# A change to a kernel

A Trainium2 kernel in raw Bass. Each change is traced through the code before it is run; then its result is given, and at the end why.

## The inputs

The reference program's inputs, by name, type and shape:

~~~text
L0_attn_x: float32 [8, 512, 128]
L0_attn_Wq: float32 [1024, 128]
L0_attn_Wk: float32 [1024, 128]
L0_attn_Wv: float32 [1024, 128]
L0_attn_Wo: float32 [128, 1024]
L0_attn_bo: float32 [128]
L0_attn_q_scale: float32 [16, 1, 64]
L0_attn_k_scale: float32 [16, 1, 64]
L0_ffn_proj_w: float32 [8, 128]
L0_ffn_proj_b: float32 [8]
L0_ffn_expert_bias: float32 [8]
L0_ffn_fc1_w: float32 [8, 256, 128]
L0_ffn_fc1_b: float32 [8, 256]
L0_ffn_fc2_w: float32 [8, 128, 256]
L0_ffn_fc2_b: float32 [8, 128]
L0_ffn_sh1_w: float32 [512, 128]
L0_ffn_sh1_b: float32 [512]
L0_ffn_sh2_w: float32 [128, 512]
L0_ffn_sh2_b: float32 [128]
L0_c: float32 [8, 128]
L0_wmod: float32 [128, 768]
~~~

## The kernel

This version passes the check below. Parts that the changes do not touch are left out, as marked.

~~~python
from contextlib import ExitStack
import concourse.bass as bass
from concourse import mybir
P = 128
ALU = mybir.AluOpType
ACT = mybir.ActivationFunctionType
AX = mybir.AxisListType
F32 = mybir.dt.float32
F32R = mybir.dt.float32r
I32 = mybir.dt.int32
U32 = mybir.dt.uint32
LN_EPS = 1e-5
# ... lines 13 to 21 left out
def after(engine, semaphore, value):
    if not (isinstance(value, int) and value <= 0):
        engine.wait_ge(semaphore, value)
def rsqrt_guess(nc, out, half, x, done):
    nc.vector.tensor_scalar(half, x, -0.5, None, ALU.mult)
    nc.vector.tensor_scalar(out.bitcast(I32), x.bitcast(I32), -0.5, RSQRT_MAGIC, ALU.mult, ALU.add).then_inc(done, 1)
def rsqrt_newton(nc, pool, out, half, tmp, c15, step, done):
    for k in range(3):
        if k:
            pool.wait_ge(step, done + 4 * k)
        nc.gpsimd.tensor_tensor(tmp, out, out, ALU.mult).then_inc(step, 1)
        pool.wait_ge(step, done + 4 * k + 1)
        nc.gpsimd.tensor_tensor(tmp, tmp, half, ALU.mult).then_inc(step, 1)
        pool.wait_ge(step, done + 4 * k + 2)
        nc.gpsimd.tensor_tensor(tmp, tmp, c15, ALU.add).then_inc(step, 1)
        pool.wait_ge(step, done + 4 * k + 3)
        nc.gpsimd.tensor_tensor(out, out, tmp, ALU.mult).then_inc(step, 1)
NEWTON_OPS = 12
def adaln_attention_moe(nc, x, Wq, Wk, Wv, Wo, bo, q_scale, k_scale, proj_w, proj_b, expert_bias,
                        fc1_w, fc1_b, fc2_w, fc2_b, sh1_w, sh1_b, sh2_w, sh2_b, c, wmod, out):
    B, N, C = x.shape
    H, DH = q_scale.shape[0], q_scale.shape[2]
    E, EH = fc1_b.shape
    SH = sh1_b.shape[0]
    NT = N // P
    HP = H // 2
    TT = B * NT
# ... lines 49 to 51 left out
    assert C == P and DH == 64 and N == 512 and HP % 4 == 0 and EH == 2 * P and SH % P == 0
    x_tok = x.rearrange("b (t p) c -> p (b t) c", p=P)
    out_tok = out.rearrange("b (t p) c -> b p t c", p=P)
    with ExitStack() as whole:
        whole.enter_context(nc.allow_non_contiguous_dma(reason="a few small vectors go on partitions"))
        def alloc(scope):
            def sb(name, shape, dt=F32):
                return scope.enter_context(nc.sbuf_tensor(name, shape, dt))
            def pb(name, shape=(P, 512)):
                return scope.enter_context(nc.psum_tensor(name, list(shape), F32))
            def sem(name):
                return scope.enter_context(nc.semaphore(name))
            return sb, pb, sem
        sb, pb, sem = alloc(whole)
        x1_all = sb("x1_all", [P, TT, C])
# ... lines 67 to 73 left out
        bank = [pb(f"bank{i}") for i in range(8)]
        with ExitStack() as scope:
            sb, pb, sem = alloc(scope)
            wqkv_h = sb("wqkv_h", [P, 3, H * DH], F32R)
            wqkv_l = sb("wqkv_l", [P, 3, H * DH], F32R)
# ... lines 79 to 84 stand in the diff
                raw_o = sb("raw_o", [P, H * DH])
                wmod_sb = sb("wmod_sb", [P, 6 * C])
# ... lines 87 to 97 left out
                s_small = sem("s_small")
# ... lines 99 to 101 left out
                s_wl = sem("s_wl")
                s_exp = sem("s_exp")
# ... lines 104 to 124 stand in the diff
                        for n in range(4):
                            pe.wait_ge(s_w[n], 16)
                            for half in range(2):
                                for r in range(4):
                                    chunk = 4 * half + r
                                    src = raw[:, n, chunk] if n < 3 else raw_o[:, chunk * P:(chunk + 1) * P]
                                    last = nc.tensor.transpose(bank[2 * n + half][:, r * P:(r + 1) * P], src, ident[:])
                                last.then_inc(s_wt, 1)
                        pe.wait_ge(s_silu, 3)
                        pe.wait_ge(s_wl, 1)
                        for v in range(6):
                            last = nc.tensor.matmul(bank[0][:, v * B:(v + 1) * B], wmod_sb[:, v * C:(v + 1) * C],
                                                    siluT[:], start=True, stop=True)
                        last.then_inc(s_mod, 1)
# ... lines 139 to 143 left out
                    def _(act):
                        act.dma_start(cT[:], c.rearrange("b c -> c b")).then_inc(s_mod_in, 16)
                        act.dma_start(wmod_sb[:], wmod).then_inc(s_mod_in, 16)
                        act.dma_start(bo_col[:], bo.rearrange("(c o) -> c o", o=1)).then_inc(s_small, 16)
                        act.dma_start(sh2b_col[:], sh2_b.rearrange("(c o) -> c o", o=1)).then_inc(s_small, 16)
                        for h in range(2):
                            act.dma_start(qs_col[h * DH:(h + 1) * DH, :],
                                          q_scale.rearrange("(hp two) o d -> two d (hp o)", two=2)[h]).then_inc(s_small, 16)
                            act.dma_start(ks_col[h * DH:(h + 1) * DH, :],
                                          k_scale.rearrange("(hp two) o d -> two d (hp o)", two=2)[h]).then_inc(s_small, 16)
                        act.dma_start(projT[:], proj_w.rearrange("e c -> c e")).then_inc(s_small, 16)
                        act.dma_start(projb_row[:], proj_b.partition_broadcast(P)).then_inc(s_small, 16)
                        act.wait_ge(s_mod_in, 32)
                        nc.scalar.activation(eT[:], cT[:], ACT.Exp, scale=-1.0).then_inc(s_exp, 1)
                        for j in range(8):
                            act.wait_ge(s_wt, j + 1)
                            nc.scalar.activation(weight_part((wqkv_h, wo_h), j // 2, j % 2), bank[j][:],
                                                 ACT.Copy).then_inc(s_wh, 1)
                    @block.vector
                    def _(dve):
                        dve.wait_ge(s_exp, 1)
                        nc.vector.tensor_scalar(eT[:], eT[:], 1.0, None, ALU.add).then_inc(s_silu, 1)
                        dve.wait_ge(s_silu, 1)
# ... lines 167 to 177 stand in the diff
                        dve.wait_ge(s_mod, 1)
                        nc.vector.tensor_copy(mod_sb[:], bank[0][:, 0:6 * B]).then_inc(s_mc, 1)
# ... lines 180 to 182 left out
                        for v in (CA, CB):
                            nc.vector.tensor_scalar(modT[:, v], mod_sb[:, v * B:(v + 1) * B], 1.0, None, ALU.add)
                        for k, v in enumerate((GA, GB)):
                            nc.vector.tensor_scalar(signT[:, k], mod_sb[:, v * B:(v + 1) * B], 0.0, 2.0,
                                                    ALU.is_ge, ALU.mult).then_inc(s_mc, 1)
                            nc.vector.scalar_tensor_tensor(out=clampT[:, k], in0=mod_sb[:, v * B:(v + 1) * B],
                                                           scalar=-1.0, in1=mod_sb[:, v * B:(v + 1) * B],
                                                           op0=ALU.mult, op1=ALU.max).then_inc(s_mc, 1)
# ... lines 191 to 193 left out
                        for k, v in enumerate((GA, GB)):
                            nc.vector.scalar_tensor_tensor(out=modT[:, v], in0=signT[:, k], scalar=-1.0,
                                                           in1=clampT[:, k], op0=ALU.add, op1=ALU.mult).then_inc(s_mc, 1)
                        dve.wait_ge(s_mc, 8)
                        nc.vector.tensor_scalar(modT[:, GA_BO], modT[:, GA], bo_col[:], None, ALU.mult)
                        nc.vector.tensor_scalar(modT[:, GB_B2], modT[:, GB], sh2b_col[:], None, ALU.mult)
# ... lines 200 to 202 left out
            qk_tok = sb("qk_tok", [P, 2, NT, 2 * P])
            v_tok = sb("v_tok", [P, 4, NT, P])
            sq = sb("sq", [P, NT, 2 * P])
            ss = sb("ss", [P, NT * 4])
# ... lines 207 to 215 stand in the diff
            probsT = sb("probsT", [P, 2, 2, NT, N])
            neg_max = sb("neg_max", [P, S_TILES])
# ... lines 218 to 220 left out
            inv_row = sb("inv_row", [P, N])
            oT = sb("oT", [P, N])
# ... lines 223 to 237 stand in the diff
            pj_copied = sem("pj_copied")
            v_copied = sem("v_copied")
            sq_done = sem("sq_done")
# ... lines 241 to 248 stand in the diff
            qh_done = sem("qh_done")
            ql_done = sem("ql_done")
# ... lines 251 to 265 left out
            av_done = sem("av_done")
            o_done = sem("o_done")
# ... lines 268 to 278 stand in the diff
            y_done = sem("y_done")
            yT_ready = sem("yT_ready")
# ... lines 281 to 289 left out
            LAST = B - 1
            P_LAG = 3
            def over_batches(engine, batch):
                batch(0)
                with engine.Fori(1, LAST) as b:
                    batch(b)
                batch(LAST)
            def is_const(b, value):
                return isinstance(b, int) and b == value
            with nc.Block() as block:
                @block.sync
                def _(sp):
                    def stacks(u, hp):
                        sp.wait_ge(kl_done, u + 1)
                        for head in range(2):
# ... lines 305 to 308 left out
                            sp.dma_start(dst[own:own + DH].bitcast(F32), src[:, QH:QL:-1].bitcast(F32)).then_inc(there, 16)
                            sp.dma_start(dst[other:other + DH].bitcast(F32), src[:, QL:QH].bitcast(F32)).then_inc(there, 16)
                    def batch(b):
                        for hp in range(HP):
                            stacks(HP * b + hp, hp)
# ... lines 314 to 327 stand in the diff
                        nc.tensor.matmul(o, hT_h[:, toks], wqkv_l[:, :, cols], start=False, stop=False)
                        nc.tensor.matmul(o, hT_l[:, toks], wqkv_h[:, :, cols], start=False,
                                         stop=True).then_inc(pj_ready, 1)
                    def transpose_q(u, hp, *free):
# ... lines 332 to 334 left out
                        for t in range(NT):
                            last = nc.tensor.transpose(XT_BANK[:, t * P:(t + 1) * P], qk_tok[:, hp % 2, t, 0:P], ident[:])
                        last.then_inc(qt_ready, 1)
                    def transpose_k(u, hp):
                        pe.wait_ge(ql_done, u + 1)
                        for t in range(NT):
                            last = nc.tensor.transpose(XT_BANK[:, t * P:(t + 1) * P], qk_tok[:, hp % 2, t, P:2 * P], ident[:])
                        last.then_inc(kt_ready, 1)
# ... lines 343 to 354 left out
                    def transpose_probs(u, i):
                        pe.wait_ge(p_done, S_TILES * u + i + 1)
                        semaphore, count = {0: (t_dve, -1), 1: (t_dve, 0), 2: (t_dve, 1), 7: (t_dve, 2)}.get(i, (t_act, i - 2))
                        after(pe, semaphore, 4 * u + count)
                        for j in range(NT):
                            last = nc.tensor.transpose(T_BANK[i % 2][:, j * P:(j + 1) * P],
                                                       probs[:, i % 4, j * P:(j + 1) * P], ident[:])
                        last.then_inc(t_ready, 1)
                    def inverse_rows(u, hp, pj):
                        pe.wait_ge(wide_done, u + 1)
                        pe.wait_ge(v_copied, pj)
                        after(pe, r_copied, u)
                        for t in range(NT):
                            last = nc.tensor.transpose(PJ_BANK[:, t * P:(t + 1) * P],
                                                       inv_wide[:, t].rearrange("p h d -> p (h d)"), ident[:])
                        last.then_inc(r_ready, 1)
                    def weigh_values(u, hp, j):
# ... lines 372 to 375 left out
                        for head in range(2):
                            rows = slice(head * DH, (head + 1) * DH)
                            last = nc.tensor.matmul(O_BANK[rows, :], v_tok[:, hp % 4, j, rows],
                                                    probsT[:, hp % 2, head, j], start=(j == 0), stop=(j == NT - 1),
                                                    skip_group_check=True)
                        if j == NT - 1:
                            last.then_inc(av_done, 1)
                    def project_out(b, u, half):
# ... lines 384 to 386 left out
                        for hp in range(half * HP // 2, (half + 1) * HP // 2):
                            nc.tensor.matmul(M_BANK[:], wo_h[:, hp], oT_h[:, hp], start=(hp == 0), stop=False)
                            nc.tensor.matmul(M_BANK[:], wo_l[:, hp], oT_h[:, hp], start=False, stop=False)
                            last = nc.tensor.matmul(M_BANK[:], wo_h[:, hp], oT_l[:, hp], start=False, stop=(hp == HP - 1))
                        if half == 1:
                            last.then_inc(y_ready, 1)
                    def transpose_y(b):
                        pe.wait_ge(y_done, b + 1)
                        for t in range(NT):
                            last = nc.tensor.transpose(M_BANK[:, t * P:(t + 1) * P], m_out[:, t * P:(t + 1) * P], ident[:])
                        last.then_inc(yT_ready, 1)
                    def transpose_ln(count, *free):
                        pe.wait_ge(hln_done, count)
                        for semaphore, value in free:
                            after(pe, semaphore, value)
                        for t in range(NT):
                            last = nc.tensor.transpose(M_BANK[:, t * P:(t + 1) * P], h_ln[:, t], ident[:])
                        last.then_inc(hlnT_ready, 1)
                    def router(b, u):
                        pe.wait_ge(h2_done, b + 1)
                        after(pe, kl_done, u)
                        for t in range(NT):
                            last = nc.tensor.matmul(M_BANK[:, t * E:(t + 1) * E], m_out[:, t * P:(t + 1) * P], projT[:],
                                                    start=True, stop=True)
                        last.then_inc(z_ready, 1)
                    def slot(b, hp, main=True, tail=True):
                        u = HP * b + hp
                        front_a = main and not (is_const(b, LAST) and hp + 2 >= HP)
                        front_b = main and not (is_const(b, LAST) and hp + 1 >= HP)
                        for i in range(S_TILES):
# ... lines 417 to 422 left out
                            if front_a and i < NT:
                                project(u + 2, (hp + 2) % HP, b + (hp + 2) // HP, i)
# ... lines 425 to 429 left out
                            if front_b and i == QT_AT:
                                side = {2: (x1_done, b), 4: (z_done, b), 5: (h1_done, b + 2)}
                                if is_const(b, LAST):
# ... lines 433 to 447 left out
                            if not is_const(b, LAST) and (hp, i) == H1T_AT and main:
                                transpose_ln(2 * b + 2, (kl_done, u + 2))
                    def batch(b):
# ... lines 451 to 459 stand in the diff
                    slot(B, 0, main=False)
                    for half in range(2):
                        project_out(LAST, HP * B, half)
                    transpose_y(LAST)
                    transpose_ln(2 * B, (x1_done, B))
# ... lines 465 to 476 stand in the diff
                            after(act, ss_done, 2 * u)
                        nc.scalar.activation(sq[:, t], qk_tok[:, hp % 2, t], ACT.Square).then_inc(sq_done, 1)
                    def high_q(u, hp):
# ... lines 480 to 482 left out
                        nc.scalar.activation(parts[:, QH], XT_BANK[:], ACT.Copy,
                                             scale=qk_scale[:, hp % HP:hp % HP + 1]).then_inc(qh_done, 1)
                    def high_k(u):
                        act.wait_ge(kt_ready, u + 1)
                        nc.scalar.activation(parts[:, KH], XT_BANK[:], ACT.Copy).then_inc(kh_done, 1)
# ... lines 488 to 495 left out
                    def copy_transposed(u, hp, i):
# ... lines 497 to 500 left out
                        nc.scalar.activation(probsT[:, hp % 2, head, :, t * P:(t + 1) * P],
                                             T_BANK[i % 2][:].rearrange("p (j q) -> p j q", j=NT),
                                             ACT.Copy).then_inc(t_act, 1)
                    def copy_inverse(u):
                        act.wait_ge(r_ready, u + 1)
                        after(act, o_done, u)
                        nc.scalar.activation(inv_row[:], PJ_BANK[:], ACT.Copy).then_inc(r_copied, 1)
                    def modulate1(b):
                        act.wait_ge(hlnT_ready, 2 * b if not isinstance(b, int) else max(2 * b, 1))
# ... lines 510 to 512 left out
                    def gate_y(b):
                        act.wait_ge(y_ready, b + 1)
                        act.wait_ge(mod2_done, b + 1)
                        act.wait_ge(hT_ready, b + 2 if not is_const(b, LAST) else LAST + 1)
                        nc.scalar.activation(m_out[:], M_BANK[:], ACT.Identity, scale=mod2[:, 0:1],
                                             bias=mod2[:, 1:2]).then_inc(y_done, 1)
                    def modulate2(b, count):
                        act.wait_ge(hlnT_ready, count)
                        nc.scalar.activation(m_out[:], M_BANK[:], ACT.Identity, scale=mod2[:, 2:3],
                                             bias=mod2[:, 3:4]).then_inc(h2_done, 1)
                    def keep_h2(b):
                        act.wait_ge(h2_done, b + 1)
                        nc.scalar.activation(h2_all[:, bass.ts(b, N)], m_out[:], ACT.Copy).then_inc(h2_kept, 1)
                    def slot(b, hp, main=True, tail=True):
                        u = HP * b + hp
                        front_a = main and not (is_const(b, LAST) and hp + 2 >= HP)
                        front_b = main and not (is_const(b, LAST) and hp + 1 >= HP)
                        for i in range(S_TILES):
# ... lines 531 to 535 left out
                            if front_a and i < NT:
                                copy_projection(u + 2, hp + 2, i)
# ... lines 538 to 541 left out
                            if front_a and i < NT:
                                square_projection(u + 2, hp + 2, i)
# ... lines 544 to 551 left out
                            if not is_const(b, LAST) and (hp, i) == (H1T_AT[0], H1T_AT[1] + 1) and main:
                                modulate1(b + 1)
                    def batch(b):
# ... lines 555 to 564 stand in the diff
                    slot(B, 0, main=False)
                    gate_y(LAST)
                    modulate2(LAST, 2 * B)
                    keep_h2(LAST)
                @block.vector
                def _(dve):
# ... lines 571 to 580 left out
                    def guess_norms(u):
                        dve.wait_ge(ss_max, u + 1)
                        rsqrt_guess(nc, rn[:], ss_half[:], ss[:], rn_guess)
                    def low_q(u, hp):
                        dve.wait_ge(qh_done, u + 1)
                        nc.vector.scalar_tensor_tensor(out=parts[:, QL], in0=XT_BANK[:],
                                                       scalar=qk_scale[:, hp % HP:hp % HP + 1],
                                                       in1=parts[:, QH].bitcast(F32), op0=ALU.mult,
                                                       op1=ALU.subtract).then_inc(ql_done, 1)
                    def low_k(u):
                        dve.wait_ge(kh_done, u + 1)
                        nc.vector.tensor_tensor(parts[:, KL], XT_BANK[:], parts[:, KH].bitcast(F32),
                                                ALU.subtract).then_inc(kl_done, 1)
# ... lines 594 to 607 left out
                    def normalise(u):
# ... lines 609 to 611 left out
                        nc.vector.tensor_tensor(oT[:], O_BANK[:], inv_row[:], ALU.mult).then_inc(o_done, 1)
                    def high_o(u, hp, b):
# ... lines 614 to 644 stand in the diff
                            last = nc.vector.tensor_copy(dst[:, k:k + 1], modT[:, v, bass.ts(b, 1)])
                        last.then_inc(done, 1)
# ... lines 647 to 650 left out
                    def low_h1(b):
                        dve.wait_ge(h1h_done, b + 1)
                        nc.vector.tensor_tensor(hT_l[:], m_out[:], hT_h[:].bitcast(F32), ALU.subtract).then_inc(hT_ready, 1)
                    def residual(b):
                        dve.wait_ge(yT_ready, b + 1)
                        rows = x1_all[:, bass.ts(b, NT)]
                        nc.vector.tensor_tensor(rows, M_BANK[:].rearrange("p (t c) -> p t c", t=NT), rows,
                                                ALU.add).then_inc(x1_done, 1)
                    def logits(b):
                        dve.wait_ge(z_ready, b + 1)
                        rows = z_all[:, bass.ts(b, NT)]
                        nc.vector.tensor_tensor(rows, M_BANK[:, 0:NT * E].rearrange("p (t e) -> p t e", t=NT),
                                                projb_row[:].unsqueeze(1).to_broadcast([P, NT, E]), ALU.add).then_inc(z_done, 1)
                    def slot(b, hp, main=True, tail=True):
                        u = HP * b + hp
                        front_a = main and not (is_const(b, LAST) and hp + 2 >= HP)
                        front_b = main and not (is_const(b, LAST) and hp + 1 >= HP)
                        for i in range(S_TILES):
# ... lines 669 to 677 stand in the diff
                                copy_transposed(u - 1, hp - 1, S_TILES - P_LAG + i)
                            if tail and i == 1:
# ... lines 680 to 694 left out
                            if not is_const(b, 0) and main:
                                if (hp, i) == (0, 5):
                                    take_mod(mod2, (GA, GA_BO, CB, SB), b - 1, mod2_done, (h2_done, b - 1))
# ... lines 698 to 723 stand in the diff
                                    low_h1(b + 1)
                    def batch(b):
# ... lines 726 to 736 stand in the diff
                        sum_squares(u, 0)
                        sum_squares(u, 1)
                        guard_squares(u)
# ... lines 740 to 755 stand in the diff
                    def normalise_qk(u, hp):
                        pool.wait_ge(rn_guess, u + 1)
                        rsqrt_newton(nc, pool, rn[:], ss_half[:], rn_t[:], c15.to_broadcast([P, NT * 4]), rn_step, NEWTON_OPS * u)
                        pool.wait_ge(rn_step, NEWTON_OPS * (u + 1))
                        qk = qk_tok[:, hp % 2].rearrange("p t (n d) -> p (t n) d", d=DH)
                        nc.gpsimd.tensor_tensor(qk, qk, rn[:].unsqueeze(2).to_broadcast([P, NT * 4, DH]),
                                                ALU.mult).then_inc(qn_done, 1)
                    def widen(u, hp):
# ... lines 764 to 766 left out
                        nc.gpsimd.tensor_tensor(inv_wide[:], src.unsqueeze(3).to_broadcast([P, NT, 2, DH]),
                                                c1.unsqueeze(2).unsqueeze(3).to_broadcast([P, NT, 2, DH]),
                                                ALU.mult).then_inc(wide_done, 1)
                    def low_o(u, hp):
# ... lines 771 to 788 stand in the diff
                            low_o(u - 1, hp - 1)
# ... lines 790 to 804 stand in the diff
            sb, pb, sem = alloc(scope)
            up_h = sb("up_h", [P, TILES, P], F32R)
# ... lines 807 to 810 left out
            b2_pad = sb("b2_pad", [P, C])
# ... lines 812 to 822 left out
            with ExitStack() as scope2:
# ... lines 824 to 871 left out
                before = rt_tile("before", (P, E, TT))
# ... lines 873 to 898 left out
                FIN_BANKS, COUNT_BANK = bank[4:7], bank[7]
# ... lines 900 to 906 left out
                with nc.Block() as block:
                    @block.sync
                    def _(sp):
                        sp.dma_start(ebias_row[:], expert_bias.partition_broadcast(P)).then_inc(s_bias, 16)
                        sp.dma_start(raw_up[:, 0:SHT], sh1_w.rearrange("(r p) c -> p r c", p=P)).then_inc(s_shared, 16)
                        sp.dma_start(raw_down[:, 0:SHT], sh2_w.rearrange("c (r h) -> c r h", h=P)).then_inc(s_shared, 16)
                        sp.dma_start(raw_up[:, SHT:], fc1_w.rearrange("e (r p) c -> p (e r) c", p=P)).then_inc(s_up, 16)
                        sp.dma_start(raw_down[:, SHT:].rearrange("p (e r) h -> p e (r h)", e=E),
                                     fc2_w.rearrange("e c h -> c e h")).then_inc(s_down, 16)
                        sp.dma_start(up_bias[:, 0:SHT], sh1_b.rearrange("(r p) -> p r", p=P)).then_inc(s_bias, 16)
                        sp.dma_start(up_bias[:, SHT:], fc1_b.rearrange("e (r p) -> p (e r)", p=P)).then_inc(s_bias, 16)
                        sp.wait_ge(s_zero, 2)
                        sp.dma_start(b2_pad[0:E, :], fc2_b).then_inc(s_bias, 16)
                        sp.wait_ge(s_bias, 64)
                        sp.wait_ge(gT2_copied, 1)
                        sp.dma_start(gate_scratch.rearrange("(h p) k -> p h k", p=P), gatesT[:]).then_inc(gT2_out, 16)
                        sp.wait_ge(gT2_out, 16)
                        sp.dma_start(gate_cols[0:E].rearrange("e (t k) -> e t k", k=P), scratch_rows).then_inc(gT2_in, 16)
                        sp.wait_ge(gT2_in, 16)
                    @block.gpsimd
                    def _(pool):
# ... lines 928 to 934 left out
                        def split_group(j):
                            pool.wait_ge(s_wh, 2 * j + 2)
                            dst, hi, full, _ = weight_group(j)
                            nc.gpsimd.tensor_tensor(dst, full, hi.bitcast(F32), ALU.subtract).then_inc(s_wl, 1)
# ... lines 939 to 956 left out
                    def _(pe):
                        def transpose_weights(j):
# ... lines 959 to 965 left out
                            for r in range(4):
                                last = nc.tensor.transpose(bank[j % 4][:, r * P:(r + 1) * P], raw[:, r], ident[:])
                            last.then_inc(s_wt, 1)
                        def count(m):
# ... lines 970 to 1015 left out
                        for h in range(TT * E // P):
                            last = nc.tensor.transpose(COUNT_BANK[:, h * P:(h + 1) * P],
# ... lines 1018 to 1157 left out
            H_BANK, Y_BANK, Z_BANK = bank[0:4], bank[4], bank[6]
# ... lines 1159 to 1178 left out
            with nc.Block() as block:
# ... lines 1180 to 1202 left out
                def _(pe):
# ... lines 1204 to 1220 left out
                    def back_to_tokens(b):
                        pe.wait_ge(yc_done, b + 1)
                        after(pe, out_done, b)
                        for t in range(NT):
                            last = nc.tensor.transpose(Z_BANK[:, t * P:(t + 1) * P], yT[:, t * P:(t + 1) * P], ident[:])
# ... lines 1226 to 1271 left out
                def _(dve):
# ... lines 1273 to 1280 left out
                    def take_mod3(b):
                        after(dve, yc_done, b)
                        for j, v in enumerate((GB, GB_B2)):
                            last = nc.vector.tensor_copy(mod3[:, j:j + 1], modT[:, v, bass.ts(b, 1)])
# ... lines 1285 to 1341 left out
~~~

## The check

Each version is built for the chip and then run in the instruction-level simulator with its race detector on. The run must end, and the outputs must be finite and agree with the reference within bounds. A version can fail by a data race, a semaphore race, a deadlock, NaN or inf, wrong values, a read of memory that it has not written, or a refusal by the build. The simulator fills memory that was never written with NaN and refuses most reads of bytes that still belong to an earlier tile.

## Change 1, to the kernel above

~~~diff
--- before.py
+++ after.py
@@ -79,6 +79,50 @@
             wo_h = sb("wo_h", [P, HP, C], F32R)
             wo_l = sb("wo_l", [P, HP, C], F32R)
             qk_scale = sb("qk_scale", [P, HP])
+            consts1 = sb("consts1", [P, 2])
+            c15, c1 = consts1[:, 0:1], consts1[:, 1:2]
+            h_ln = sb("h_ln", [P, NT, C])
+            stats = sb("stats", [P, NT, 6])
+            mean_var = sb("mean_var", [P, NT, 2])
+            var_eps = sb("var_eps", [P, NT])
+            var_half = sb("var_half", [P, NT])
+            rstd = sb("rstd", [P, NT])
+            rstd_t = sb("rstd_t", [P, NT])
+            st1_done = sem("st1_done")
+            ve_done = sem("ve_done")
+            ln_guess = sem("ln_guess")
+            ln_step = sem("ln_step")
+            hln_done = sem("hln_done")
+            hlnT_ready = sem("hlnT_ready")
+            s_const = sem("s_const")
+            x_in = sem("x_in")
+            def tile_of(b, t):
+                return x1_all[:, bass.ds(b * NT + t, 1)].rearrange("p o c -> p (o c)")
+            def tile_stats(b):
+                for t in range(NT):
+                    nc.vector.bn_stats(stats[:, t], tile_of(b, t)).then_inc(st1_done, 1)
+            def stats_there(dve, count):
+                dve.wait_ge(st1_done, (2 * NT) * count + NT)
+                after(dve, hln_done, count)
+            def aggregate(dve, count):
+                for t in range(NT):
+                    nc.vector.bn_aggr(mean_var[:, t], stats[:, t]).then_inc(st1_done, 1)
+                dve.wait_ge(st1_done, (2 * NT) * (count + 1))
+                after(dve, ln_step, NEWTON_OPS * count)
+                nc.vector.tensor_scalar(var_eps[:], mean_var[:, :, 1], LN_EPS, None, ALU.add).then_inc(ve_done, 1)
+            def guess_std(dve, count):
+                dve.wait_ge(ve_done, count + 1)
+                rsqrt_guess(nc, rstd[:], var_half[:], var_eps[:], ln_guess)
+            def inverse_std(pool, count):
+                pool.wait_ge(ln_guess, count + 1)
+                rsqrt_newton(nc, pool, rstd[:], var_half[:], rstd_t[:], c15.to_broadcast([P, NT]), ln_step, NEWTON_OPS * count)
+            def ln_rows(dve, b, count):
+                dve.wait_ge(ln_step, NEWTON_OPS * (count + 1))
+                after(dve, hlnT_ready, count)
+                for t in range(NT):
+                    last = nc.vector.tensor_scalar(h_ln[:, t], tile_of(b, t), mean_var[:, t, 0:1], rstd[:, t:t + 1],
+                                                   ALU.subtract, ALU.mult)
+                last.then_inc(hln_done, 1)
             with ExitStack() as scope0:
                 sb, pb, sem = alloc(scope0)
                 raw = sb("raw", [P, 3, HP, C])
@@ -104,21 +148,26 @@
                 s_silu = sem("s_silu")
                 s_mod = sem("s_mod")
                 s_mc = sem("s_mc")
-                s_x = sem("s_x")
                 with nc.Block() as block:
                     @block.sync
                     def _(sp):
                         for n, w in enumerate((Wq, Wk, Wv)):
                             sp.dma_start(raw[:, n], w.rearrange("(r p) c -> p r c", p=P)).then_inc(s_w[n], 16)
+                            if n == 0:
+                                sp.dma_start(x1_all[:, 0:NT], x_tok[:, 0:NT]).then_inc(x_in, 16)
                         sp.dma_start(raw_o[:], Wo).then_inc(s_w[3], 16)
-                        sp.dma_start(x1_all[:], x_tok).then_inc(s_x, 16)
-                        sp.wait_ge(s_x, 16)
+                        sp.wait_ge(s_small, 8 * 16)
+                        sp.dma_start(x1_all[:, NT:], x_tok[:, NT:]).then_inc(x_in, 16)
                     @block.gpsimd
                     def _(pool):
                         nc.gpsimd.memset(ident[:], 0.0).then_inc(s_ident, 1)
                         pool.wait_ge(s_ident, 1)
                         nc.gpsimd.affine_select(out=ident[:], in_=ident[:], compare_op=ALU.not_equal, fill=1.0,
                                                 base=0, pattern=[[-1, P]], channel_multiplier=1).then_inc(s_ident, 1)
+                        nc.gpsimd.memset(c15, 1.5).then_inc(s_const, 1)
+                        nc.gpsimd.memset(c1, 1.0).then_inc(s_const, 1)
+                        pool.wait_ge(s_const, 2)
+                        inverse_std(pool, 0)
                     @block.tensor
                     def _(pe):
                         pe.wait_ge(s_ident, 2)
@@ -167,11 +216,18 @@
                         nc.vector.reciprocal(eT[:], eT[:]).then_inc(s_silu, 1)
                         dve.wait_ge(s_silu, 2)
                         nc.vector.tensor_tensor(siluT[:], eT[:], cT[:], ALU.mult).then_inc(s_silu, 1)
+                        dve.wait_ge(x_in, 16)
+                        tile_stats(0)
+                        stats_there(dve, 0)
+                        aggregate(dve, 0)
+                        guess_std(dve, 0)
                         for j in range(8):
                             dve.wait_ge(s_wh, j + 1)
                             nc.vector.tensor_tensor(weight_part((wqkv_l, wo_l), j // 2, j % 2), bank[j][:],
                                                     weight_part((wqkv_h, wo_h), j // 2, j % 2).bitcast(F32),
                                                     ALU.subtract).then_inc(s_wl, 1)
+                            if j == 5:
+                                ln_rows(dve, 0, 0)
                         dve.wait_ge(s_small, 8 * 16)
                         nc.vector.scalar_tensor_tensor(out=qk_scale[:], in0=qs_col[:], scalar=float(DH) ** -0.5,
                                                        in1=ks_col[:], op0=ALU.mult, op1=ALU.mult)
@@ -207,9 +263,6 @@
             rn = sb("rn", [P, NT * 4])
             rn_t = sb("rn_t", [P, NT * 4])
             ss_half = sb("ss_half", [P, NT * 4])
-            consts1 = sb("consts1", [P, 2])
-            c15, c1 = consts1[:, 0:1], consts1[:, 1:2]
-            var_half = sb("var_half", [P, NT])
             parts = sb("parts", [P, 4, N], F32R)
             stack = sb("stack", [P, 2, 2, 3, N], F32R)
             probs = sb("probs", [P, 4, N])
@@ -223,15 +276,10 @@
             oT_h = sb("oT_h", [P, HP, N], F32R)
             oT_l = sb("oT_l", [P, HP, N], F32R)
             m_out = sb("m_out", [P, N])
-            h_ln = sb("h_ln", [P, NT, C])
-            stats = sb("stats", [P, NT, 6])
-            mean_var = sb("mean_var", [P, NT, 2])
-            var_eps = sb("var_eps", [P, NT])
-            rstd = sb("rstd", [P, NT])
-            rstd_t = sb("rstd_t", [P, NT])
             mod1 = sb("mod1", [P, 2])
             mod2 = sb("mod2", [P, 4])
             S_BANK, T_BANK, O_BANK, PJ_BANK = bank[0:3], bank[3:5], bank[5], bank[6]
+            FRONT_BANKS = bank[0:7] + bank[0:1]
             XT_BANK = M_BANK = bank[7]
             hT_ready = sem("hT_ready")
             pj_ready = sem("pj_ready")
@@ -241,8 +289,6 @@
             ss_done = sem("ss_done")
             ss_max = sem("ss_max")
             rn_guess = sem("rn_guess")
-            ln_guess = sem("ln_guess")
-            s_const = sem("s_const")
             rn_step = sem("rn_step")
             qn_done = sem("qn_done")
             qt_ready = sem("qt_ready")
@@ -268,11 +314,6 @@
             oh_done = sem("oh_done")
             ol_done = sem("ol_done")
             mod1_done = sem("mod1_done")
-            st1_done = sem("st1_done")
-            ve_done = sem("ve_done")
-            ln_step = sem("ln_step")
-            hln_done = sem("hln_done")
-            hlnT_ready = sem("hlnT_ready")
             h1_done = sem("h1_done")
             h1h_done = sem("h1h_done")
             y_ready = sem("y_ready")
@@ -314,14 +355,17 @@
                     over_batches(sp, batch)
                 @block.tensor
                 def _(pe):
-                    def project(u, hp, wb, t):
-                        if t == 0:
+                    def project(u, hp, wb, t, front=None):
+                        if front is not None:
+                            pe.wait_ge(hT_ready, 1)
+                            after(pe, v_copied, front + 1 - 7)
+                        elif t == 0:
                             pe.wait_ge(hT_ready, wb + 1)
                             after(pe, r_copied, u - 3)
                             after(pe, v_copied, NT * u)
                         else:
                             pe.wait_ge(v_copied, NT * u + t)
-                        o = PJ_BANK[:, 0:3 * P].rearrange("p (n c) -> p n c", n=3)
+                        o = (PJ_BANK if front is None else FRONT_BANKS[front])[:, 0:3 * P].rearrange("p (n c) -> p n c", n=3)
                         cols = slice(hp * P, (hp + 1) * P)
                         toks = slice(t * P, (t + 1) * P)
                         nc.tensor.matmul(o, hT_h[:, toks], wqkv_h[:, :, cols], start=True, stop=False)
@@ -451,9 +495,9 @@
                         for hp in range(HP):
                             slot(b, hp, tail=not (is_const(b, 0) and hp == 0))
                     transpose_ln(1)
-                    for hp in range(2):
+                    for w in range(2):
                         for t in range(NT):
-                            project(hp, hp, 0, t)
+                            project(w, w, 0, t, front=NT * w + t)
                     transpose_q(0, 0, (h1_done, 1))
                     transpose_k(0, 0)
                     over_batches(pe, batch)
@@ -465,12 +509,12 @@
                     router(LAST, 0)
                 @block.scalar
                 def _(act):
-                    def copy_projection(u, hp, t):
+                    def copy_projection(u, hp, t, bank=PJ_BANK):
                         act.wait_ge(pj_ready, NT * u + t + 1)
                         if t == 0:
                             after(act, av_done, u - 3)
-                        nc.scalar.activation(qk_tok[:, hp % 2, t], PJ_BANK[:, 0:2 * P], ACT.Copy).then_inc(pj_copied, 1)
-                        nc.scalar.activation(v_tok[:, hp % 4, t], PJ_BANK[:, 2 * P:3 * P], ACT.Copy).then_inc(v_copied, 1)
+                        nc.scalar.activation(qk_tok[:, hp % 2, t], bank[:, 0:2 * P], ACT.Copy).then_inc(pj_copied, 1)
+                        nc.scalar.activation(v_tok[:, hp % 4, t], bank[:, 2 * P:3 * P], ACT.Copy).then_inc(v_copied, 1)
                     def square_projection(u, hp, t):
                         act.wait_ge(pj_copied, NT * u + t + 1)
                         if t == 0:
@@ -555,10 +599,10 @@
                         for hp in range(HP):
                             slot(b, hp, tail=not (is_const(b, 0) and hp == 0))
                     modulate1(0)
-                    for hp in range(2):
+                    for w in range(2):
                         for t in range(NT):
-                            copy_projection(hp, hp, t)
-                            square_projection(hp, hp, t)
+                            copy_projection(w, w, t, FRONT_BANKS[NT * w + t])
+                            square_projection(w, w, t)
                     high_q(0, 0)
                     high_k(0)
                     over_batches(act, batch)
@@ -614,31 +658,6 @@
                         dve.wait_ge(o_done, u + 1)
                         after(dve, y_ready, b)
                         nc.vector.tensor_copy(oT_h[:, hp % HP], oT[:]).then_inc(oh_done, 1)
-                    def tile_of(b, t):
-                        return x1_all[:, bass.ds(b * NT + t, 1)].rearrange("p o c -> p (o c)")
-                    def tile_stats(b, count):
-                        for t in range(NT):
-                            nc.vector.bn_stats(stats[:, t], tile_of(b, t)).then_inc(st1_done, 1)
-                    def stats_there(count):
-                        dve.wait_ge(st1_done, (2 * NT) * count + NT)
-                        after(dve, hln_done, count)
-                    def aggregate(count):
-                        for t in range(NT):
-                            nc.vector.bn_aggr(mean_var[:, t], stats[:, t]).then_inc(st1_done, 1)
-                        dve.wait_ge(st1_done, (2 * NT) * (count + 1))
-                        after(dve, ln_step, NEWTON_OPS * count)
-                        nc.vector.tensor_scalar(var_eps[:], mean_var[:, :, 1], LN_EPS, None, ALU.add).then_inc(ve_done, 1)
-                    def guess_std(count):
-                        dve.wait_ge(ve_done, count + 1)
-                        rsqrt_guess(nc, rstd[:], var_half[:], var_eps[:], ln_guess)
-                    def ln_rows(b, count):
-                        dve.wait_ge(ln_step, NEWTON_OPS * (count + 1))
-                        after(dve, hlnT_ready, count)
-                        for t in range(NT):
-                            last = nc.vector.tensor_scalar(
-                                h_ln[:, t], tile_of(b, t),
-                                mean_var[:, t, 0:1], rstd[:, t:t + 1], ALU.subtract, ALU.mult)
-                        last.then_inc(hln_done, 1)
                     def take_mod(dst, cols, b, done, free):
                         after(dve, *free)
                         for k, v in enumerate(cols):
@@ -669,9 +688,9 @@
                             if main and not is_const(b, 0) and (hp, i) == (2, 5):
                                 dve.wait_ge(x1_done, b)
                             if main and not is_const(b, 0) and (hp, i) == (2, 6):
-                                stats_there(2 * b)
+                                stats_there(dve, 2 * b)
                             if main and not is_const(b, LAST) and (hp, i) == (3, 7):
-                                stats_there(2 * b + 1)
+                                stats_there(dve, 2 * b + 1)
                             if main:
                                 row_max(u, i)
                             if tail and i < P_LAG:
@@ -698,26 +717,26 @@
                                 if (hp, i) == YT_AT:
                                     residual(b - 1)
                                 if (hp, i) == (2, 5):
-                                    tile_stats(b - 1, 2 * b)
+                                    tile_stats(b - 1)
                                 if (hp, i) == (2, 6):
-                                    aggregate(2 * b)
+                                    aggregate(dve, 2 * b)
                                 if (hp, i) == (2, 7):
-                                    guess_std(2 * b)
+                                    guess_std(dve, 2 * b)
                                 if (hp, i) == (3, 5):
-                                    ln_rows(b - 1, 2 * b)
+                                    ln_rows(dve, b - 1, 2 * b)
                                 if (hp, i) == Z_AT:
                                     logits(b - 1)
                             if not is_const(b, LAST) and main:
                                 nth = 2 * b + 1
                                 if (hp, i) == (3, 6):
-                                    tile_stats(b + 1, nth)
+                                    tile_stats(b + 1)
                                     take_mod(mod1, (CA, SA), b + 1, mod1_done, (h1_done, b + 1))
                                 if (hp, i) == (3, 7):
-                                    aggregate(nth)
+                                    aggregate(dve, nth)
                                 if (hp, i) == (4, 0):
-                                    guess_std(nth)
+                                    guess_std(dve, nth)
                                 if (hp, i) == (4, 5):
-                                    ln_rows(b + 1, nth)
+                                    ln_rows(dve, b + 1, nth)
                                 if (hp, i) == (5, 5):
                                     high_h1(b + 1)
                                 if (hp, i) == (5, 6):
@@ -726,11 +745,6 @@
                         for hp in range(HP):
                             slot(b, hp, tail=not (is_const(b, 0) and hp == 0))
                     take_mod(mod1, (CA, SA), 0, mod1_done, (h1_done, 0))
-                    tile_stats(0, 0)
-                    stats_there(0)
-                    aggregate(0)
-                    guess_std(0)
-                    ln_rows(0, 0)
                     high_h1(0)
                     low_h1(0)
                     for u in range(2):
@@ -740,16 +754,17 @@
                         guess_norms(u)
                     low_q(0, 0)
                     low_k(0)
+                    dve.wait_ge(x_in, 32)
                     over_batches(dve, batch)
                     slot(B, 0, main=False)
                     take_mod(mod2, (GA, GA_BO, CB, SB), LAST, mod2_done, (h2_done, LAST))
                     residual(LAST)
                     dve.wait_ge(x1_done, B)
-                    tile_stats(LAST, 2 * B - 1)
-                    stats_there(2 * B - 1)
-                    aggregate(2 * B - 1)
-                    guess_std(2 * B - 1)
-                    ln_rows(LAST, 2 * B - 1)
+                    tile_stats(LAST)
+                    stats_there(dve, 2 * B - 1)
+                    aggregate(dve, 2 * B - 1)
+                    guess_std(dve, 2 * B - 1)
+                    ln_rows(dve, LAST, 2 * B - 1)
                     logits(LAST)
                 @block.gpsimd
                 def _(pool):
@@ -771,18 +786,15 @@
                         pool.wait_ge(oh_done, u + 1)
                         nc.gpsimd.tensor_tensor(oT_l[:, hp % HP], oT[:], oT_h[:, hp % HP].bitcast(F32),
                                                 ALU.subtract).then_inc(ol_done, 1)
-                    def inverse_std(count):
-                        pool.wait_ge(ln_guess, count + 1)
-                        rsqrt_newton(nc, pool, rstd[:], var_half[:], rstd_t[:], c15.to_broadcast([P, NT]), ln_step, NEWTON_OPS * count)
                     def slot(b, hp, main=True, tail=True):
                         u = HP * b + hp
                         front_a = main and not (is_const(b, LAST) and hp + 2 >= HP)
                         if tail:
                             widen(u - 1, hp - 1)
                         if not is_const(b, 0) and main and hp == 3:
-                            inverse_std(2 * b)
+                            inverse_std(pool, 2 * b)
                         if not is_const(b, LAST) and main and hp == 4:
-                            inverse_std(2 * b + 1)
+                            inverse_std(pool, 2 * b + 1)
                         if front_a:
                             normalise_qk(u + 2, hp + 2)
                         if tail:
@@ -790,15 +802,11 @@
                     def batch(b):
                         for hp in range(HP):
                             slot(b, hp, tail=not (is_const(b, 0) and hp == 0))
-                    nc.gpsimd.memset(c15, 1.5).then_inc(s_const, 1)
-                    nc.gpsimd.memset(c1, 1.0).then_inc(s_const, 1)
-                    pool.wait_ge(s_const, 2)
-                    inverse_std(0)
                     for u in range(2):
                         normalise_qk(u, u)
                     over_batches(pool, batch)
                     slot(B, 0, main=False)
-                    inverse_std(2 * B - 1)
+                    inverse_std(pool, 2 * B - 1)
         TILES = SH // P + E * (EH // P)
         SHT = SH // P
         with ExitStack() as scope:
~~~

### Trace

1. The hunks, in order.
 - Early scope: `consts1`, `h_ln`, `stats`, `mean_var`, `var_eps`, `var_half`, `rstd`, `rstd_t`, their semaphores and a new `x_in` are allocated before `scope0`. The LayerNorm helpers move there and take the engine as a parameter.
 - First block, sync: `x1_all` is loaded by two DMAs, tiles 0:NT and NT:, both on `x_in`. The semaphore `s_x` and its closing wait go.
 - First block, gpsimd: the memsets of `c15` and `c1`, and `inverse_std(pool, 0)`.
 - First block, vector: statistics for batch 0 before the split loop, and `ln_rows` at j == 5.
 - Later allocations removed; `FRONT_BANKS = bank[0:7] + bank[0:1]` added.
 - PE `project` and ACT `copy_projection` get a bank choice for the eight prologue projections.
 - Vector: the prologue loses the LayerNorm of batch 0 and gains `dve.wait_ge(x_in, 32)`; the other calls get the engine.
 - gpsimd: the prologue loses its memsets and `inverse_std(0)`.

2. Names and space. `alloc(scope)` is in force when the new tensors and semaphores are made, so they outlive `scope0`. `h_ln` is 4*128*4 = 2048 bytes per partition and the rest is tens of bytes; all of it was allocated in this scope before. `tile_of` reads `x1_all`, which comes from `whole`. Each moved name is defined before its first use.

3. LayerNorm chain for count 0. `tile_stats(0)` raises `st1_done` to 4; `stats_there` waits 2*4*0+4 = 4. `aggregate` raises it to 8 and waits 8 before reading `mean_var`. `ve_done` reaches 1, `guess_std` waits 1, and `ln_guess` reaches 1. Pool has `c15` after `s_const` 2, waits `ln_guess` 1, and takes `ln_step` to 12. `ln_rows` waits `ln_step` 12, with no free wait at count 0, and raises `hln_done` to 1. PE's `transpose_ln(1)` waits 1 in the next block. For the next use, count 1, the statistics wait is 8+4 = 12 and `after(dve, hln_done, 1)` guards `mean_var`. The counts agree; the dropped `count` argument of `tile_stats` was not used.

4. Can the first block deadlock? Vector waits `x_in` 16, which a sync DMA behind no wait supplies. It next waits `s_wh`, which ACT raises from PE transposes of `s_w` loads, and `ln_step`, which Pool raises after Vector's own guess. PE's `s_silu` 3 and `s_wl` 1 come before and at j = 0. Sync waits `s_small` 128, which is eight ACT DMAs: 2, then 2 per half for two halves, then 2, equal to 8*16. None of these forms a cycle.

5. Front banks. Fronts 0 to 6 have v_copied targets -6 to 0, so `after` skips them; they use banks 0 to 6 once each. Front 7 uses bank 0 after `v_copied` 1. That copy is the second ACT read of bank 0, and ACT is strict FIFO per the Trainium skill's PSUM page, so the `pj_copied` read is ahead of it. ACT reads `bank` as the parameter, `FRONT_BANKS[NT*w+t]`, after `pj_ready` NT*u+t+1: front 7 waits 8. Slot calls keep `PJ_BANK`.

6. Could the first scores write bank 0 while ACT still copies front 7? The scores need the stacks; sync waits `kl_done` 1, which follows `kh_done` 1 from `high_k(0)`. ACT issues `high_k(0)` after all eight copies, and its queue is FIFO. The score lines themselves are left out. T_BANK waits `p_done`, later still. `project` for u = 2, t = 0 waits `v_copied` 8 before bank 6. Bank 7 is untouched by the fronts, and `transpose_q` waits `h1_done`. On the printed lines the banks hold.

7. Who orders the second half of x? Batch 1's tiles are first read by `tile_stats(b + 1)` inside batch 0, after `dve.wait_ge(x_in, 32)`. 32 is the total of both DMAs, so it proves both landed. The printed readers and the residual write sit on Vector behind it. The removed sync wait is replaced for this consumer.

8. Does `dve.wait_ge(x_in, 16)` prove the first half? The increments are `x1_all[:, 0:NT]` with +16 and `x1_all[:, NT:]` with +16, both from sync. Between their issues stand the other weight loads and `sp.wait_ge(s_small, 8 * 16)`. That wait counts only ACT's small loads; ACT issues all of them at once, with no wait on Vector or on `x_in`. So a schedule exists in which `s_small` is 128 and the second DMA starts while the first is in flight, before Vector reaches its wait.

9. Can the mixture meet 16? The Trainium skill's DMA page says a DMA's engines each post their own +1, that completion is not FIFO per issuing engine, and that two DMAs in flight sharing one semaphore let a wait for the earlier one pass on the later one's early increments. For example, 10 increments of the first plus 6 of the second make 16 with six engines' data of the first missing. `bn_stats` would then read tiles without an order. Sharing the sync queue is not a substitute, by the same page.

10. Is another wait hiding this? Vector's path to the wait passes `s_exp` and `s_silu`, which derive from `s_mod_in`, not from x. The sync engine never waits `x_in`. No printed line places the first DMA's completion, or Vector's wait, before the second issue. Elsewhere the printed code gives each weight its own `s_w[n]`, and waits for `s_small`, `s_mod_in` and `s_bias` at their full totals; `x_in` at 16 of 32 is the exception.

11. Remaining places. The argument changes in the loop, 2*b and 2*b+1, and the last 2*B-1, match the old values. `c1` is read by Pool's `widen` after `s_const` and the block change. The operands are SBUF for Pool and legal; the PSUM users are PE, ACT and Vector only.

12. Weighing. The bank rotation, the counts and the statistics chain close. One place stays open: the 16 wait on `x_in`, which either of two unordered DMAs can help meet. Values may still come out right in simulated time, because the delay probably spaces the DMAs, but a race detector judges order rather than timing. The forecast is a semaphore race on `x_in`; the doubt is whether the detector treats two DMAs of one queue as ordered.

Verdict before the run: it fails with a semaphore race (chance of passing: 27 in 100).

### Result

The version failed with a semaphore race.

~~~text
SemaphoreRace: SP (I-58) increments semaphore 107:x_in from 16 to 32 and is not ordered after DVE (I-179)'s wait for it >= 16, which can be met by SP (I-53) (incremented it to 16) and also by this update: on hardware the wait may pass after either.
~~~

## Trying a fix

Steps 8 and 9 found this. The message's SP I-53 is the `x1_all[:, 0:NT]` load, I-58 the `x1_all[:, NT:]` load, and DVE I-179 the wait for `x_in` at 16. I-58 must be ordered after I-53's increment, which a sync wait before its issue supplies.

~~~diff
--- before.py
+++ after.py
@@ -158,4 +158,5 @@
                         sp.dma_start(raw_o[:], Wo).then_inc(s_w[3], 16)
                         sp.wait_ge(s_small, 8 * 16)
+                        sp.wait_ge(x_in, 16)
                         sp.dma_start(x1_all[:, NT:], x_tok[:, NT:]).then_inc(x_in, 16)
                     @block.gpsimd
~~~

With the new wait the second load starts only after the full 16 of the first, so only the first can meet Vector's wait at 16, and 32 still proves both. The first load stands behind no wait, so sync cannot deadlock there. No count or space changes. The remaining risk is a second fault behind this one, such as in the front banks or in the load that may outlast the first block; the printed waits appear to cover both. Chance of passing: 88 in 100.

The patched version passed the check.

The pass confirms that the added `sp.wait_ge(x_in, 16)` removes the reported race, and the check finds no second fault behind it; the patched version was not run on a chip. The "must" in the text before the run is too strict: ordering I-58 after Vector's wait I-179 would also have been enough. It cures the fault: the second load is issued only after the first has landed. It gives up any overlap of those two loads. No run tested the front banks or the moved LayerNorm hunks alone, so neither is proven singly.

## Why change 1 failed

The rule is in the Trainium skill's DMA page: a DMA's engines post their increments separately, so with two DMAs in flight on one semaphore the wait for the earlier one can pass before its data has landed. Before the change one DMA loaded all of x on `s_x`, and sync waited for its full 16 within the block. On a chip the mixture could let `bn_stats` read tiles not yet landed, by that page; not run there.

The trace in hindsight. The forecast was right, and steps 8 and 9 decided it. Step 10's "`x_in` at 16 of 32 is the exception" holds among the DMA semaphores printed with both their increments and their waits; a partial wait such as `pe.wait_ge(s_wl, 1)` is on a counter that Vector's compute instructions raise in order. Its "each weight its own `s_w[n]`" is too wide: that covers Wq, Wk, Wv and Wo, while `sh1_w` and `sh2_w` share `s_shared`. Step 1 is false in saying that the moved helpers take the engine as a parameter: `tile_of` and `tile_stats` take none, and the `tile_stats` calls only lose their count. The result settles the doubt in step 12: the detector does not treat these two DMAs of one queue as ordered. Step 6 rested partly on left-out score lines, as it said; the patched version's pass shows no fault there.

To carry over. When one load is split into two DMAs on one semaphore and a consumer waits for the first part's count, check that the second DMA cannot be issued before the first has landed or that wait has passed; a shared queue does not order their increments.
